# A change to a kernel

A Trainium2 kernel in raw Bass. Each change is traced through the code before it is run; then its result is given, and at the end why.

## The inputs

From the reference program:

~~~python
kernel_name = 'mk_adaln_d1_jaxref_r8_c929d4'
~~~

The reference program's inputs, by name, type and shape:

~~~text
L0_attn_x: float32 [16, 256, 128]
L0_attn_ln1_w: float32 [128]
L0_attn_Wq: float32 [128, 128]
L0_attn_Wk: float32 [128, 128]
L0_attn_Wv: float32 [128, 128]
L0_attn_rel_bias: float32 [32, 16]
L0_attn_scale: float32 [16]
L0_attn_Wo: float32 [128, 128]
L0_attn_ln2_w: float32 [128]
L0_attn_W1: float32 [128, 512]
L0_attn_W2: float32 [512, 128]
L0_ffn_gate_w: float32 [32, 128]
L0_ffn_w1: float32 [32, 128, 96]
L0_ffn_w3: float32 [32, 128, 96]
L0_ffn_w2: float32 [32, 96, 128]
L0_ffn_e_bias: float32 [32]
L0_c: float32 [16, 128]
L0_wmod: float32 [128, 768]
~~~

## The kernel

This version passes the check below. Parts that the changes do not touch are left out, as marked.

~~~python
from contextlib import ExitStack
import numpy as np
import concourse.bass as bass
from concourse import mybir
ALU = mybir.AluOpType
ACT = mybir.ActivationFunctionType
F32 = mybir.dt.float32
BF16 = mybir.dt.bfloat16
I32 = mybir.dt.int32
U32 = mybir.dt.uint32
AX_X = mybir.AxisListType.X
RMAX = bass.bass_isa.ReduceOp.max
P = 128
NB, SEQ, D = 16, 256, 128
TPB = SEQ // P
NT = NB * TPB
H, HD = 16, 8
HID = 512
NBUCKET, MAXDIST = 32, 128
NE, TOPK, INNER = 32, 4, 96
LN_EPS, RMS_EPS, KQ_EPS = 1e-5, 1e-6, 1e-6
MASKED = -1e30
SAFE = 80.0
RL = 3 * P
UNITS = H // 2
HW = SEQ + P
UW = 2 * HW
SLOT = 64
REGION = NB * SEQ + P
DUMMY = NE * REGION
XTILES = NT * TOPK + NE
XG = 4
XSTEPS = XTILES // XG
GROUP = 4
S_A, S_B = 0, 2
PRE, CTX = 4, 6
def bucket_one_hot():
    out = np.zeros((NBUCKET, RL), np.float32)
    exact = NBUCKET // 2
    for d in range(1, SEQ):
        if d < exact:
            n = d
        else:
            big = np.log(np.float32(d) / np.float32(exact)) / np.float32(np.log(MAXDIST / exact))
            n = min(exact + int(np.float32(big * np.float32(NBUCKET - exact))), NBUCKET - 1)
        out[n, d + P - 1] = 1.0
    return out
def build(nc, x, ln1_w, Wq, Wk, Wv, rel_bias, scale, Wo, ln2_w, W1, W2, gate_w, w1, w3, w2, e_bias, c, wmod,
          onehot, out):
    ctx = ExitStack()
    with ctx:
        def sb(name, shape, dt=F32):
            return ctx.enter_context(nc.sbuf_tensor(name, shape, dt))
        def sem(name):
            return ctx.enter_context(nc.semaphore(name))
        def dram(name, shape):
            return nc.dram_tensor(name, shape, F32, kind="Internal").ap()
# ... lines 58 to 62 left out
        ident = sb("ident", [P, P])
        identb = sb("identb", [P, P], BF16)
        tri = sb("tri", [P, P], BF16)
        onesb = sb("onesb", [P, P], BF16)
# ... lines 67 to 71 left out
        w1s = sb("w1s", [P, HID])
        w2s = sb("w2s", [P, HID // P, D])
# ... lines 74 to 76 left out
        gateT = sb("gateT", [P, NE])
# ... lines 78 to 89 left out
        X = sb("X", [P, NT, D])
        Y = sb("Y", [P, NT, D])
        BIAS = sb("BIAS", [P, UNITS, UW])
# ... lines 93 to 100 left out
        XH = sb("XH", [P, TPB, D])
# ... lines 102 to 104 left out
        QKN = sb("QKN", [P, 2 * TPB * P])
        QKR = sb("QKR", [P, 2 * TPB * P])
        sq = QKR
        SLOTS = sb("SLOTS", [P, 2, TPB * H, SLOT], BF16)
        QKT = [sb(f"QKT{i}", [P, 2, UNITS, SEQ], BF16) for i in range(2)]
        V = [sb(f"V{i}", [P, TPB, H, 32]) for i in range(2)]
        NARG = 2 * TPB * H + TPB
# ... lines 112 to 116 left out
        L = [sb(f"L{i}", [P, UW]) for i in range(2)]
        LM = sb("LM", [P, UW])
        PR = [sb(f"PR{i}", [P, UW]) for i in range(4)]
        YT = sb("YT", [P, H // 4, SEQ])
        rden = sb("rden", [P, TPB, H])
        YN = sb("YN", [P, TPB, D])
        YNT = sb("YNT", [P, SEQ])
        mT = [YT[:, 2 * i, :] for i in range(2)]
        YS = [YT[:, 2 * i + 1, :].rearrange("p (t d) -> p t d", t=TPB) for i in range(2)]
        hid = [sb(f"hid{i}", [P, HID // P, SEQ]) for i in range(2)]
# ... lines 127 to 133 left out
        H2T = [PR[i][:, SEQ:2 * SEQ] for i in range(2)]
# ... lines 135 to 139 left out
        OH = sb("OH", [P, TPB, TOPK, NE])
        OHT = sb("OHT", [P, TPB, TOPK, NE])
        maskb = sb("maskb", [P, TPB, NE], BF16)
        seen = sb("seen", [P, NE], BF16)
# ... lines 144 to 147 left out
        mean_g = sb("mean_g", [P, GROUP * TPB])
        rstd_g = sb("rstd_g", [P, GROUP * TPB])
        var_g = sb("var_g", [P, GROUP * TPB])
        tg = [sb(f"tg{i}", [P, GROUP * TPB]) for i in range(3)]
        IDX = sb("IDX", [P, NT * TOPK])
        RK = sb("RK", [P, NT * TOPK])
        WT = sb("WT", [P, NT * TOPK])
# ... lines 155 to 165 left out
        POS = sb("POS", [P, NT * TOPK], I32)
        BIG = V[0][:, :, :, :].rearrange("p t h s -> p (t h s)")
# ... lines 168 to 171 left out
        aa = [QKN[:, 0:XG * INNER], QKR[:, 0:XG * INNER]]
        aT = [hid[1][:, 0:2, :].rearrange("p a b -> p (a b)"), YT[:, 2:4, :].rearrange("p a b -> p (a b)")]
        yo = [hid[1][:, 2:4, :].rearrange("p a b -> p (a b)"), YT[:, 0:2, :].rearrange("p a b -> p (a b)")]
        gidx = [sb(f"gidx{i}", [P, TOPK], I32) for i in range(2)]
        G = [SLOTS[:, i, :, :].rearrange("p a b -> p (a b)").bitcast(F32)[:, 0:TOPK * D]
             .rearrange("p (k d) -> p k d", k=TOPK) for i in range(2)]
        acc = [sb(f"acc{i}", [P, D]) for i in range(2)]
        PS = ctx.enter_context(nc.psum_tensor("PS", [P, 8, 512], F32))
        names = """ld_c ld_x ld_w ld_b ld_e pool_c pool_s pool_n credit
            sc_act sc_dve sc_pe md_pe md_dve wr_mod ld_mod gt_pe gt_dve dr_pe dr_dve wr_dist rep_dist ld_bias bias0
            dve_s ln_ready flag_ready x_stats
            xh_ready xt_done hT_ready qkv_done sq_done ss_ready rs_done v_ready qn_done parts slots_ready qkt_done
            qkt_act qkt_dve qk_done l_ready g_max g_in g_dve exp_done pv_done yt_ready o2_done o3_done o4_done
            ynt_ready o5_done y_ready
            c_s ys_staged m_t m_tev m_hid relu_act relu_dve m_z z_done x_done
            m_s rt_s rg_s h2_free h2_ready r_t r_tev r_lg r_th r_mask r_rank r_evac pos_ready
            d_s cnt_pe zero_ready zero_done x_meta x_rows0 x_rows1 x_rows2 x_rows3 sc_done tv_pe tv_ready rows_ready t_ready w_free
            xt_pe xt_ev gu_pe sg_act a_dve at_pe at_act y_pe y_ev yst y_free pos_all settled hr_ready
            idx_in gsem0 gsem1 acc_s acc_ready g_free ost0 ost1 e_s scat0 scat1 pool_g""".split()
        s = {n: sem(n) for n in names}
        block = ctx.enter_context(nc.Block())
        def bank(b, n=512, m=0):
            return PS[:, b, m:m + n]
        def settle(eng):
            eng.sem_inc(s["settled"], 1)
        class Steps:
            def __init__(self, eng, name, start=0, alone=False):
                self.eng, self.sem, self.n, self.at, self.alone = eng, s[name], start, 0, alone
            def __call__(self, ins):
                ins.then_inc(self.sem, 1)
                self.n += 1
                return ins
            def wait(self):
                self.eng.wait_ge(self.sem, self.at + self.n)
                if self.alone:
                    settle(self.eng)
        def rsqrt(eng, step, y, a, t1, t2, fused=True):
# ... lines 209 to 224 left out
        def mean_var(dve, step, n=NT, mean=mean, var=var, tmp=rstd, st1=st1, st2=st2):
            step.wait()
            step(dve.tensor_tensor(st1[:, 0:n], stats[:, 0:n, 1], stats[:, 0:n, 4], ALU.add))
            step(dve.tensor_tensor(st2[:, 0:n], stats[:, 0:n, 1], stats[:, 0:n, 4], ALU.subtract))
            step(dve.tensor_tensor(tmp[:, 0:n], stats[:, 0:n, 2], stats[:, 0:n, 5], ALU.add))
            step.wait()
            step(dve.tensor_scalar(mean[:, 0:n], st1[:, 0:n], 0.5, None, ALU.mult))
            step(dve.scalar_tensor_tensor(st2[:, 0:n], st2[:, 0:n], 0.25, st2[:, 0:n], ALU.mult, ALU.mult))
            step.wait()
            step(dve.scalar_tensor_tensor(var[:, 0:n], tmp[:, 0:n], 1.0 / D, st2[:, 0:n], ALU.mult, ALU.add))
        def load_many(engine, table, at, top):
            return nc.values_load_multi_w_load_instructions(table[:, bass.ds(at, 8)], engines=[engine], min_val=0,
                                                            max_val=top)[1]
        def row_stats(dve, step, src):
            for n in range(NT):
                last = dve.bn_stats(stats[:, n, :], src[:, n, :])
            step(last)
        def tok(buf, b, t=0, n=1):
            return buf[:, bass.ds(b * TPB + t, n), :]
        def tok1(buf, b, t):
            return tok(buf, b, t).rearrange("p a d -> p (a d)")
        @block.sync
        def _(sp):
# ... lines 248 to 269 left out
            for h in range(H):
                for n, w in ((0, SEQ), (1, P)):
                    src = bass.AP(dist_rep.tensor, h * P * RL + P - 1, [[RL - 1, P], [1, w]])
                    at = (h % 2) * HW + (SEQ if n else 0)
                    sp.dma_start(BIAS[:, h // 2, at:at + w], src).then_inc(s["ld_bias"], 16)
            sp.wait_ge(s["md_dve"], 2)
            sp.dma_start(mod_rows, mrow[:, :, :].rearrange("b m d -> b (m d)")).then_inc(s["wr_mod"], 16)
# ... lines 277 to 295 left out
            def load_pair(i, buf):
                rows = load_many(mybir.EngineType.SP, rows_of, i * XG, DUMMY)
                for j in range(2 * XG):
                    sp.dma_start(xg[buf + j // XG][:, (j % XG) * P:(j % XG + 1) * P],
                                 xs[bass.ds(rows[j], P), :]).then_inc(s[f"x_rows{buf + j // XG}"], 16)
# ... lines 301 to 319 left out
        def _(pool):
# ... lines 321 to 349 left out
            STEPS_N = 15
# ... lines 351 to 366 left out
            def h_copy(b, par):
                pool.wait_ge(s["o5_done"], b + 1)
                settle(pool)
                pool.wait_ge(s["hT_ready"], b + 1)
                settle(pool)
                pool.tensor_copy(hR[par][:, :], hT[par][:, :]).then_inc(s["hr_ready"], 1)
            def row_max(b, units):
                with pool.If(big == 1):
                    for u in units:
                        pool.wait_ge(s["g_in"], b * UNITS + u + 1)
                        settle(pool)
                        pool.partition_all_reduce(LM[:, :], L[u % 2][:, :], P, RMAX).then_inc(s["g_max"], 1)
            def sequence(b, par, last=False):
                if not last:
                    norms(b + 1)
                row_max(b, range(0, 2))
                if not last:
                    h_copy(b + 1, 1 - par)
                row_max(b, range(2, UNITS))
# ... lines 386 to 392 left out
            sequence(NB - 1, 1, last=True)
            def scatter(g, first=False):
                for j in range(GROUP):
                    b = g * GROUP + j
                    pool.wait_ge(s["pos_ready"], b + 1)
                    settle(pool)
                    for t in range(TPB):
# ... lines 400 to 404 left out
                    if not first or j > 0:
                        pool.wait_ge(s[f"scat{(j + 1) % 2}"], (g * GROUP + j + 1) // 2 * (TPB * TOPK * 16))
                        pool.sem_inc(s["h2_free"], 1)
            pool.sem_inc(s["h2_free"], GROUP)
# ... lines 409 to 434 left out
        def _(act):
# ... lines 436 to 441 left out
            def make_hT(b, par):
                act.wait_ge(s["xt_done"], b + 1 + 1)
                act.wait_ge(s["hr_ready"], b + 1)
                a, c0 = modT[:, bass.ds(b + NB, 1)], modT[:, bass.ds(b, 1)]
                act.activation(hT[par][:, :], bank(CTX, SEQ, SEQ), ACT.Identity, bias=c0, scale=a)
                act.activation(hsq[:, :], bank(CTX, SEQ, SEQ), ACT.Square, bias=c0, scale=a).then_inc(s["hT_ready"], 1)
            def squares(b):
                act.wait_ge(s["qkv_done"], b + 1)
                act.activation(sq[:, :].rearrange("p (q t d) -> p t q d", q=2, t=TPB),
                               PS[:, PRE:PRE + TPB, 0:2 * D].rearrange("p t (q d) -> p t q d", q=2),
                               ACT.Square).then_inc(s["sq_done"], 1)
            def values(b, par):
                act.wait_ge(s["qn_done"], b + 1)
                for t in range(TPB):
                    last = act.activation(V[par][:, t, :, 0:HD],
                                          bank(PRE + t, D, 2 * D).rearrange("p (h d) -> p h d", h=H),
                                          ACT.Identity, scale=rs[:, 2 * TPB * H + t:2 * TPB * H + t + 1])
                last.then_inc(s["v_ready"], 1)
            def qk_half(b, par, qk):
                act.wait_ge(s["qkt_done"], b * 4 + 2 * qk + 1)
                act.activation(QKT[par][:, qk, :, 0:P], bank(PRE).bitcast(BF16).rearrange("p (u t) -> p u t", u=UNITS),
                               ACT.Copy).then_inc(s["qkt_act"], 1)
            def exp(b, u):
                act.wait_ge(s["l_ready"], b * UNITS + u + 1 + 2)
                if u % 2 == 0:
                    act.wait_ge(s["pv_done"], b * 4 + u // 2 + 1)
                act.activation(PR[u % 4][:, :], L[u % 2][:, :], ACT.Exp).then_inc(s["exp_done"], 1)
            def context(b, half):
                act.wait_ge(s["pv_done"], b * 4 + 2 * half + 2 + 2)
                act.activation(YT[:, 2 * half:2 * half + 2, :].rearrange("p g t -> p (g t)"), bank(CTX + half),
                               ACT.Copy).then_inc(s["yt_ready"], 1)
            def yn_T(b):
                act.wait_ge(s["o4_done"], b + 1)
                act.activation(YNT[:, :], bank(CTX, SEQ), ACT.Copy).then_inc(s["ynt_ready"], 1)
            def y_out(b):
                act.wait_ge(s["o5_done"], b + 1 + 2)
                act.activation(tok(Y, b, 0, TPB), bank(CTX + 1, SEQ).rearrange("p (t d) -> p t d", t=TPB),
                               ACT.Copy).then_inc(s["y_ready"], 1)
            def sequence(b, par, first=False, last=False, last_two=False):
                exp(b, 0)
                exp(b, 1)
# ... lines 483 to 514 left out
                b = two * 2 + 1
                sequence(b, 1)
                sequence(b + 1, 0)
            sequence(NB - 3, 1)
            sequence(NB - 2, 0, last_two=True)
            sequence(NB - 1, 1, last=True, last_two=True)
            yn_T(NB - 1)
            y_out(NB - 1)
            def group(g, mlp=True, route=True):
                for j in range(GROUP):
                    m, r, par = g * GROUP + j, (g - 1) * GROUP + j, j % 2
                    if mlp:
                        act.wait_ge(s["m_t"], m + 1)
                        act.activation(mT[par], bank(0, SEQ), ACT.Copy).then_inc(s["m_tev"], 1)
                    if route:
                        act.wait_ge(s["r_t"], r + 1)
                        act.activation(H2T[par], bank(4, SEQ), ACT.Copy).then_inc(s["r_tev"], 1)
                    if mlp:
                        act.wait_ge(s["m_hid"], m + 1)
                        act.activation(hid[par][:, 0:2, :].rearrange("p c t -> p (c t)"), bank(1),
                                       ACT.Relu).then_inc(s["relu_act"], 1)
                    if route:
                        act.wait_ge(s["r_lg"], r + 1)
                        act.activation(th[:, :, :].rearrange("p t e -> p (t e)"), bank(5, TPB * NE),
                                       ACT.Tanh, scale=0.5).then_inc(s["r_th"], 1)
            group(0, route=False)
            with act.Fori(1, NB // GROUP) as g:
                group(g)
            group(NB // GROUP, mlp=False)
            def silu(i, par):
                act.wait_ge(s["gu_pe"], i + 1)
                act.wait_ge(s["a_dve"], i + 1)
                act.activation(sg[par].rearrange("p (a b i) -> p a b i", a=2, b=2),
                               PS[:, 2 + 2 * par:4 + 2 * par, 0:4 * INNER]
                               .rearrange("p a (b g i) -> p a b g i", b=2, g=2)[:, :, :, 0, :],
                               ACT.Silu).then_inc(s["sg_act"], 1)
            def a_T(i, par):
                act.wait_ge(s["at_pe"], i + 1)
                act.wait_ge(s["y_pe"], i + 1)
                act.activation(aT[par][0:INNER, :], PS[0:INNER, 2 + 2 * par, :], ACT.Copy).then_inc(s["at_act"], 1)
            act.sem_inc(s["at_act"], 2)
            with act.Fori(0, XSTEPS // 2) as two:
# ... lines 557 to 562 left out
        def _(pe):
# ... lines 564 to 567 left out
            pe.wait_ge(s["sc_dve"], 1)
            pe.transpose(bank(0, NB), cth[:, :], ident[0:NB, 0:NB]).then_inc(s["sc_pe"], 1)
            pe.wait_ge(s["sc_dve"], 2)
            wm = modb[:, 0:2, :, :].rearrange("p a b d -> p (a b d)")
# ... lines 572 to 576 left out
            pe.wait_ge(s["ld_w"], 16 * 11)
            pe.transpose(bank(4, NE), gate[:, :], ident[0:NE, 0:NE]).then_inc(s["gt_pe"], 1)
            pe.wait_ge(s["gt_dve"], 1)
            def x_T(b, first=False):
                pe.wait_ge(s["xh_ready"], b + 1)
                if not first:
                    pe.wait_ge(s["hT_ready"], b)
                for t in range(TPB):
                    last = pe.transpose(bank(CTX, P, SEQ + t * P), XH[:, t, :], ident[:, :])
                last.then_inc(s["xt_done"], 1)
            def qkv(b, par):
                pe.wait_ge(s["hT_ready"], b + 1)
                pe.wait_ge(s["qkt_act"], 2 * b + 2)
                pe.wait_ge(s["qkt_dve"], 2 * b + 2)
                for t in range(TPB):
                    pe.matmul(bank(PRE + t, 3 * D), hT[par][:, t * P:(t + 1) * P], wqkv[:, :], start=True, stop=True)
                    last = pe.matmul(bank(PRE + t, 1, 3 * D), hsq[:, t * P:(t + 1) * P], ones[:, :], start=True, stop=True)
                last.then_inc(s["qkv_done"], 1)
# ... lines 595 to 607 left out
            def scores(b, par, u):
                if u == 0:
                    pe.wait_ge(s["qkt_act"], 2 * b + 2 + 2)
                    pe.wait_ge(s["qkt_dve"], 2 * b + 2 + 2)
                pe.wait_ge(s["l_ready"], b * UNITS + u + 1)
                at = S_A if u % 2 == 0 else S_B
                for j in range(2):
                    r = slice(SLOT * j, SLOT * j + 6 * HD)
                    pe.matmul(bank(at + j, SEQ), QKT[par][r, 1, u, 0:P], QKT[par][r, 0, u, :], start=True, stop=True)
                    last = pe.matmul(bank(at + j, P, SEQ), QKT[par][r, 1, u, P:SEQ], QKT[par][r, 0, u, P:SEQ],
                                     start=True, stop=True)
                last.then_inc(s["qk_done"], 1)
            def products(b, par, g, h_done=None):
# ... lines 621 to 635 left out
                pe.matmul(dst[:, 0:1], V[par][:, 1, 4 * g:4 * g + 4, :].rearrange("p h d -> p (h d)"), ones[:, :],
                          start=False, stop=True, skip_group_check=True).then_inc(s["pv_done"], 1)
            def ctx_T(b):
                pe.wait_ge(s["yt_ready"], 2 * b + 2)
                for t in range(TPB):
                    for g in range(H // 4):
                        last = pe.transpose(bank(CTX + t, P, g * P), YT[:, g, t * P:(t + 1) * P], ident[:, :])
                last.then_inc(s["o2_done"], 1)
            def yn_T(b):
                pe.wait_ge(s["o3_done"], b + 1)
                for t in range(TPB):
                    last = pe.transpose(bank(CTX, P, t * P), YN[:, t, :], ident[:, :])
                last.then_inc(s["o4_done"], 1)
            def y_out(b, par):
                pe.wait_ge(s["ynt_ready"], b + 1 + 1)
                pe.wait_ge(s["hr_ready"], b + 1 + 2)
                for t in range(TPB):
                    cols = slice(t * P, (t + 1) * P)
                    pe.matmul(bank(CTX + 1, P, t * P), YNT[:, cols], wo[:, :], start=True, stop=False)
                    last = pe.matmul(bank(CTX + 1, P, t * P), hR[par][:, cols], ident[:, :], start=False, stop=True)
                last.then_inc(s["o5_done"], 1)
            def sequence(b, par, first=False, last=False, last_two=False):
                scores(b, par, 0)
                scores(b, par, 1)
# ... lines 660 to 694 left out
                sequence(b + 1, 0)
            sequence(NB - 3, 1)
            sequence(NB - 2, 0, last_two=True)
            sequence(NB - 1, 1, last=True, last_two=True)
            ctx_T(NB - 1)
            yn_T(NB - 1)
            y_out(NB - 1, 1)
            pe.wait_ge(s["y_ready"], NB + 1)
            def group(g, mlp=True, route=True):
                for j in range(GROUP):
                    m, r, par = g * GROUP + j, (g - 1) * GROUP + j, j % 2
                    if mlp:
                        pe.wait_ge(s["ys_staged"], m + 1)
                        for t in range(TPB):
                            last = pe.transpose(bank(0, P, t * P), YS[par][:, t, :], ident[:, :])
                        last.then_inc(s["m_t"], 1)
                    if route:
                        pe.wait_ge(s["h2_ready"], r + 1)
                        for t in range(TPB):
                            last = pe.transpose(bank(4, P, t * P), H2[j][:, t, :], ident[:, :])
                        last.then_inc(s["r_t"], 1)
                    if mlp:
                        pe.wait_ge(s["m_tev"], m + 1)
                        for ch in range(HID // P):
                            last = pe.matmul(bank(1 + ch // 2, SEQ, (ch % 2) * SEQ), w1s[:, ch * P:(ch + 1) * P],
                                             mT[par], start=True, stop=True)
                        last.then_inc(s["m_hid"], 1)
                    if route:
                        pe.wait_ge(s["r_tev"], r + 1)
                        for t in range(TPB):
                            last = pe.matmul(bank(5, NE, t * NE), H2T[par][:, t * P:(t + 1) * P], gateT[:, :],
                                             start=True, stop=True)
                        last.then_inc(s["r_lg"], 1)
                    if mlp:
                        pe.wait_ge(s["relu_act"], m + 1)
                        pe.wait_ge(s["relu_dve"], m + 1)
                        pe.wait_ge(s["z_done"], m + 1)
                        for t in range(TPB):
                            for ch in range(HID // P):
                                last = pe.matmul(bank(3, P, t * P), hid[par][:, ch, t * P:(t + 1) * P], w2s[:, ch, :],
                                                 start=(ch == 0), stop=(ch == HID // P - 1))
                        last.then_inc(s["m_z"], 1)
                    if route:
                        pe.wait_ge(s["r_mask"], r + 1)
                        pe.matmul(bank(6, NE), tri[:, :], maskb[:, 0, :], start=True, stop=False)
                        pe.matmul(bank(6, NE), onesb[:, :], seen[:, :], start=False, stop=True)
                        pe.matmul(bank(6, NE, NE), tri[:, :], maskb[:, 1, :], start=True, stop=False)
                        pe.matmul(bank(6, NE, NE), onesb[:, :], maskb[:, 0, :], start=False, stop=False)
                        pe.matmul(bank(6, NE, NE), onesb[:, :], seen[:, :], start=False, stop=True).then_inc(s["r_rank"], 1)
            group(0, route=False)
            with pe.Fori(1, NB // GROUP) as g:
                group(g)
            group(NB // GROUP, mlp=False)
            pe.wait_ge(s["pos_ready"], NB)
            pe.matmul(bank(0, NE), onesb[:, :], seen[:, :], start=True, stop=True).then_inc(s["cnt_pe"], 1)
            pe.wait_ge(s["tv_ready"], 1)
            for j in range(4):
                last = pe.matmul(PS[0:1, 1, j * P:(j + 1) * P], tv[:, j:j + 1], ident[:, :], start=True, stop=True)
            last.then_inc(s["tv_pe"], 1)
            pe.wait_ge(s["t_ready"], 1)
# ... lines 755 to 757 left out
            def rows_T(i, buf, turn):
                pe.wait_ge(s[f"x_rows{buf}"], 16 * XG * (turn + 1))
                pe.wait_ge(s["xt_ev"], i + 1)
                for j in range(XG):
                    last = pe.transpose(bank(buf % 2, P, j * P), xg[buf][:, j * P:(j + 1) * P], ident[:, :])
                last.then_inc(s["xt_pe"], 1)
            def gate_up(i, par, experts):
                pe.wait_ge(s["xt_ev"], i + 1 + 2)
                pe.wait_ge(s["a_dve"], i + 1)
                pe.wait_ge(s["at_act"], i + 1)
                settle(pe)
                for j, e in enumerate(experts):
                    last = pe.matmul(bank(2 + 2 * par + j // 2, 2 * INNER, (j % 2) * 2 * INNER),
                                     xgT[par][:, j * P:(j + 1) * P], w13[:, bass.ds(e * (2 * INNER), 2 * INNER)],
                                     start=True, stop=True)
                last.then_inc(s["gu_pe"], 1)
            def a_T(i, par):
                pe.wait_ge(s["a_dve"], i + 1 + 2)
                for j in range(XG):
                    last = pe.transpose(PS[0:INNER, 2 + 2 * par, j * P:(j + 1) * P], aa[par][:, j * INNER:(j + 1) * INNER],
                                        ident[:, :])
                last.then_inc(s["at_pe"], 1)
            def down(i, par, experts):
                pe.wait_ge(s["at_act"], i + 1 + 2)
                pe.wait_ge(s["y_ev"], i + 1)
                settle(pe)
                for j, e in enumerate(experts):
                    last = pe.matmul(bank(6 + par, P, j * P), aT[par][0:INNER, j * P:(j + 1) * P], w2f[:, bass.ds(e * D, D)],
                                     start=True, stop=True)
                last.then_inc(s["y_pe"], 1)
# ... lines 788 to 802 left out
        def _(dve):
# ... lines 804 to 806 left out
            dve.sem_inc(s["z_done"], 1)
# ... lines 808 to 848 left out
            dve.memset(qscale[0:1, 0, :], 0.0)
            dve.tensor_copy(gateT[:, :], bank(4, NE)).then_inc(s["gt_dve"], 1)
            dve.wait_ge(s["pool_c"], 1)
            st(dve.memset(nt1[0:32, 0:32], 0.0))
# ... lines 853 to 877 left out
            def x_hat(b):
                dve.wait_ge(s["xt_done"], b + 1)
                for t in range(TPB):
                    last = dve.tensor_scalar(XH[:, t, :], tok1(X, b, t), mean[:, bass.ds(b * TPB + t, 1)],
                                              rstd[:, bass.ds(b * TPB + t, 1)], ALU.subtract, ALU.mult)
                last.then_inc(s["xh_ready"], 1)
            def sums(b):
                dve.wait_ge(s["sq_done"], b + 1)
                dve.tensor_reduce(nt1[:, 0:nqk], sq[:, :].rearrange("p (n d) -> p n d", d=HD), AX_X, ALU.add)
                dve.tensor_scalar(arg[:, nqk:], PS[:, PRE:PRE + TPB, 3 * D], 1.0 / D, RMS_EPS, ALU.mult, ALU.add
                                  ).then_inc(s["ss_ready"], 1)
            def normalize_qk(b):
                dve.wait_ge(s["rs_done"], b + 1)
                for t in range(TPB):
                    last = dve.tensor_tensor(
                        QKN[:, :].rearrange("p (q t h d) -> p q t h d", q=2, t=TPB, h=H)[:, :, t, :, :],
                        bank(PRE + t, 2 * D).rearrange("p (q h d) -> p q h d", q=2, h=H),
                        rs[:, 0:nqk].rearrange("p (q t h) -> p q t h", q=2, t=TPB)[:, :, t, :].unsqueeze(3)
                        .to_broadcast([P, 2, H, HD]), ALU.mult)
                last.then_inc(s["qn_done"], 1)
            def slot(qk, at, n=1, every=1):
                v = SLOTS[:, qk, :, :].rearrange("p th (n e) -> p th n e", e=HD)
                return v[:, :, at:at + every * (n - 1) + 1:every, :]
            def split(b):
                dve.wait_ge(s["qn_done"], b + 1)
                qn, qr = ([v[:, qk * SEQ:(qk + 1) * SEQ].rearrange("p (th d) -> p th d", d=HD) for qk in range(2)]
                          for v in (QKN, QKR))
                def copies(v, n):
                    return v.unsqueeze(2).to_broadcast([P, TPB * H, n, HD])
                dve.tensor_copy(slot(0, 0, 3), copies(qn[0], 3)).then_inc(s["parts"], 1)
                dve.tensor_copy(slot(1, 1, 3, 2), copies(qn[1], 3)).then_inc(s["parts"], 1)
                dve.wait_ge(s["parts"], b * 6 + 1)
                dve.tensor_tensor(qr[0], qn[0], slot(0, 0)[:, :, 0, :], ALU.subtract).then_inc(s["parts"], 1)
                dve.wait_ge(s["parts"], b * 6 + 2)
                dve.tensor_tensor(qr[1], qn[1], slot(1, 1)[:, :, 0, :], ALU.subtract).then_inc(s["parts"], 1)
                dve.wait_ge(s["parts"], b * 6 + 3)
                dve.tensor_copy(slot(0, 3, 2), copies(qr[0], 2)).then_inc(s["parts"], 1)
                dve.wait_ge(s["parts"], b * 6 + 4)
                dve.tensor_copy(slot(1, 2, 2, 2), copies(qr[1], 2)).then_inc(s["parts"], 1)
                dve.wait_ge(s["parts"], b * 6 + 5)
                dve.tensor_tensor(slot(0, 5)[:, :, 0, :], qr[0], slot(0, 3)[:, :, 0, :], ALU.subtract
                                  ).then_inc(s["slots_ready"], 1)
                dve.wait_ge(s["parts"], b * 6 + 6)
                dve.tensor_tensor(slot(1, 0)[:, :, 0, :], qr[1], slot(1, 2)[:, :, 0, :], ALU.subtract
                                  ).then_inc(s["slots_ready"], 1)
            def qk_half(b, par, qk):
                dve.wait_ge(s["qkt_done"], b * 4 + 2 * qk + 2)
                dve.tensor_copy(QKT[par][:, qk, :, P:SEQ], bank(PRE + 1).bitcast(BF16).rearrange("p (u t) -> p u t", u=UNITS)
                                ).then_inc(s["qkt_dve"], 1)
# ... lines 927 to 931 left out
                def plus_bias():
                    return dve.tensor_tensor(L[u % 2][:, :].rearrange("p (j w) -> p j w", j=2), PS[:, at:at + 2, 0:HW],
                                             BIAS[:, u, :].rearrange("p (j w) -> p j w", j=2), ALU.add)
# ... lines 935 to 945 left out
            def normalize(b):
                dve.wait_ge(s["o2_done"], b + 1)
                v = PS[:, CTX:CTX + TPB, :].rearrange("p t (h s) -> p t h s", s=32)
                dve.reciprocal(rden[:, :, :], v[:, :, :, HD]).then_inc(s["c_s"], 1)
                dve.wait_ge(s["c_s"], b + 1)
                dve.tensor_tensor(YN[:, :, :].rearrange("p t (h d) -> p t h d", d=HD), v[:, :, :, 0:HD],
                                  rden[:, :, :].unsqueeze(3).to_broadcast([P, TPB, H, HD]), ALU.mult).then_inc(s["o3_done"], 1)
            def sequence(b, par, first=False, last=False, last_two=False):
                if not last:
                    sums(b + 1)
# ... lines 956 to 991 left out
            st.wait()
            st(dve.tensor_tensor(st1[:, :], mean[:, :], mean[:, :], ALU.mult))
            st.wait()
            st(dve.scalar_tensor_tensor(var[:, :], st1[:, :], RMS_EPS, var[:, :], ALU.add, ALU.add))
            st.wait()
            rsqrt(dve, st, rstd[:, :], var[:, :], st1[:, :], st2[:, :])
            st.wait()
            dve.wait_ge(s["ld_mod"], 16)
            dve.memset(zeros, 0.0).then_inc(s["zero_ready"], 1)
            STEPS_M, STEPS_R, STEPS_G = 4, 15, 17
            def stage(b, par):
                dve.tensor_scalar(YS[par], tok(Y, b, 0, TPB), 0.0, None, ALU.add).then_inc(s["ys_staged"], 1)
            def relu(b, par):
                dve.wait_ge(s["m_hid"], b + 1)
                dve.tensor_scalar(hid[par][:, 2:4, :].rearrange("p c t -> p (c t)"), bank(2), 0.0, None,
                                  ALU.max).then_inc(s["relu_dve"], 1)
            def mlp_out(b, j):
                step = Steps(dve, "m_s")
                step.at = b * STEPS_M
                dve.wait_ge(s["m_z"], b + 1)
                for t in range(TPB):
                    last = dve.scalar_tensor_tensor(zt[:, t, :], bank(3, P, t * P), rstd[:, bass.ds(b * TPB + t, 1)],
                                                    YS[j % 2][:, t, :], ALU.mult, ALU.add)
                last.then_inc(s["z_done"], 1)
                dve.wait_ge(s["z_done"], b + 1 + 1)
                step(dve.tensor_tensor(zt[:, :, :], zt[:, :, :], modb[:, bass.ds(b, 1), 0, :].to_broadcast([P, TPB, D]),
                                       ALU.mult))
                step.wait()
                step(dve.tensor_tensor(tok(X, b, 0, TPB), tok(X, b, 0, TPB), zt[:, :, :], ALU.add))
                step.wait()
                settle(dve)
                for t in range(TPB):
                    step(dve.bn_stats(stats[:, j * TPB + t, :], tok1(X, b, t)))
                step.wait()
                assert step.n == STEPS_M, step.n
            def group_stats(g):
                step = Steps(dve, "rg_s")
                step.at = g * STEPS_G
                mean_var(dve, step, GROUP * TPB, mean_g, var_g, tg[0], tg[1], tg[2])
                step.wait()
                step(dve.tensor_scalar(var_g[:, :], var_g[:, :], LN_EPS, None, ALU.add))
                step.wait()
                rsqrt(dve, step, rstd_g[:, :], var_g[:, :], tg[1][:, :], tg[2][:, :])
                step.wait()
                assert step.n == STEPS_G, step.n
            def modulated(b, j):
                step = Steps(dve, "rt_s")
                step.at = b * STEPS_R
                dve.wait_ge(s["h2_free"], b + 1)
                for t in range(TPB):
                    c_ = j * TPB + t
                    last = dve.tensor_scalar(H2[j][:, t, :], tok1(X, b, t), mean_g[:, c_:c_ + 1], rstd_g[:, c_:c_ + 1],
                                             ALU.subtract, ALU.mult)
                step(last)
                step.wait()
                step(dve.tensor_tensor(H2[j], H2[j], modb[:, bass.ds(b, 1), 2, :].to_broadcast([P, TPB, D]), ALU.mult))
                step.wait()
                dve.tensor_tensor(H2[j], H2[j], modb[:, bass.ds(b, 1), 1, :].to_broadcast([P, TPB, D]),
                                  ALU.add).then_inc(s["h2_ready"], 1)
            ids = nt1[:, 0:TPB * TOPK]
            oht = OHT[:, :, :, :].rearrange("p t k e -> p (t k) e")
            def pick(b):
                step = Steps(dve, "rt_s", start=2)
                step.at = b * STEPS_R
                dve.wait_ge(s["r_th"], b + 1)
                step(dve.tensor_scalar(score[:, :, :], th[:, :, :], 0.5, 0.5, ALU.mult, ALU.add))
                step.wait()
                step(dve.tensor_tensor(sel[:, :, :], score[:, :, :], ebias[:, :].unsqueeze(1).to_broadcast([P, TPB, NE]), ALU.add))
                step.wait()
                settle(dve)
                for t in range(TPB):
                    last = dve.max(top[:, t, :], sel[:, t, :])
                step(last)
                step.wait()
                settle(dve)
                for t in range(TPB):
                    last = dve.max_index(topi[:, t, :], top[:, t, :], sel[:, t, :])
                step(last)
                step.wait()
                step(dve.tensor_copy(ids.rearrange("p (t k) -> p t k", t=TPB), topi[:, :, 0:TOPK]))
                step.wait()
                oh = OH[:, :, :, :].rearrange("p t k e -> p (t k) e")
                step(dve.tensor_tensor(oh, iota_e[:, :].unsqueeze(1).to_broadcast([P, TPB * TOPK, NE]),
                                       ids.unsqueeze(2).to_broadcast([P, TPB * TOPK, NE]), ALU.is_equal))
                step.wait()
                dve.tensor_reduce(maskb[:, :, :], OH[:, :, :, :].rearrange("p t k e -> p t e k"), AX_X, ALU.max
                                  ).then_inc(s["r_mask"], 1)
                dve.tensor_scalar(IDX[:, bass.ds(b * TPB * TOPK, TPB * TOPK)], ids, 0.0, None, ALU.add)
                step(dve.tensor_tensor(OHT[:, :, :, :], OH[:, :, :, :],
                                       score[:, :, :].unsqueeze(2).to_broadcast([P, TPB, TOPK, NE]), ALU.mult))
                step.wait()
                step(dve.tensor_reduce(rk[:, :], oht, AX_X, ALU.add))
                step.wait()
                step(dve.tensor_reduce(wsum[:, :], rk[:, :].rearrange("p (t k) -> p t k", t=TPB), AX_X, ALU.add))
                step.wait()
                step(dve.reciprocal(wsum[:, :], wsum[:, :]))
                step.wait()
                dve.tensor_tensor(WT[:, bass.ds(b * TPB * TOPK, TPB * TOPK)].rearrange("p (t k) -> p t k", t=TPB),
                                  rk[:, :].rearrange("p (t k) -> p t k", t=TPB),
                                  wsum[:, :].unsqueeze(2).to_broadcast([P, TPB, TOPK]), ALU.mult)
                assert step.n == STEPS_R - 3, step.n
            def place(b, j):
                step = Steps(dve, "rt_s", start=STEPS_R - 3)
                step.at = b * STEPS_R
                dve.wait_ge(s["r_rank"], b + 1)
                step(dve.tensor_tensor(OHT[:, :, :, :], OH[:, :, :, :],
                                       bank(6, TPB * NE).rearrange("p (t e) -> p t e", t=TPB).unsqueeze(2)
                                       .to_broadcast([P, TPB, TOPK, NE]), ALU.mult))
                step(dve.tensor_tensor(seen[:, :], seen[:, :], maskb[:, 0, :], ALU.add))
                step.wait()
                dve.tensor_tensor(seen[:, :], seen[:, :], maskb[:, 1, :], ALU.add)
                step(dve.tensor_reduce(rk[:, :], oht, AX_X, ALU.add))
                step.wait()
                dve.tensor_scalar(RK[:, bass.ds(b * TPB * TOPK, TPB * TOPK)], rk[:, :], 0.0, None, ALU.add)
                dve.scalar_tensor_tensor(posi[j][:, :], ids, float(REGION), rk[:, :], ALU.mult, ALU.add
                                         ).then_inc(s["pos_ready"], 1)
                assert step.n == STEPS_R, step.n
            def group(g, mlp=True, route=True):
                for j in range(GROUP):
                    m, r = g * GROUP + j, (g - 1) * GROUP + j
                    if mlp:
                        stage(m, j % 2)
                    if route:
                        modulated(r, j)
                    if mlp:
                        relu(m, j % 2)
                    if route:
                        pick(r)
                    if mlp:
                        mlp_out(m, j)
                    if route:
                        place(r, j)
                if mlp:
                    group_stats(g)
            group(0, route=False)
            with dve.Fori(1, NB // GROUP) as g:
                group(g)
            group(NB // GROUP, mlp=False)
            dve.wait_ge(s["cnt_pe"], 1)
            st(dve.tensor_copy(cnt[:, :], bank(0, NE)))
# ... lines 1132 to 1162 left out
            NPK = NT * TOPK // 4
# ... lines 1164 to 1175 left out
            def rows_ev(i, par):
                dve.wait_ge(s["xt_pe"], i + 1)
                dve.tensor_copy(xgT[par], bank(par)).then_inc(s["xt_ev"], 1)
            def act_mul(i, par):
                dve.wait_ge(s["sg_act"], i + 1)
                dve.tensor_tensor(aa[par].rearrange("p (a b i) -> p a b i", a=2, b=2),
                                  sg[par].rearrange("p (a b i) -> p a b i", a=2, b=2),
                                  PS[:, 2 + 2 * par:4 + 2 * par, 0:4 * INNER]
                                  .rearrange("p a (b g i) -> p a b g i", b=2, g=2)[:, :, :, 1, :],
                                  ALU.mult).then_inc(s["a_dve"], 1)
            def y_evac(i, par):
                dve.wait_ge(s["y_pe"], i + 1 + 2)
                dve.wait_ge(s["y_free"], i + 1)
                dve.tensor_copy(yo[par], bank(6 + par)).then_inc(s["y_ev"], 1)
# ... lines 1190 to 1219 left out
NAMES = ["x", "ln1_w", "Wq", "Wk", "Wv", "rel_bias", "scale", "Wo", "ln2_w", "W1", "W2", "gate_w", "w1", "w3", "w2",
         "e_bias", "c", "wmod"]
def kernel(L0_attn_x, L0_attn_ln1_w, L0_attn_Wq, L0_attn_Wk, L0_attn_Wv, L0_attn_rel_bias, L0_attn_scale,
# ... lines 1223 to 1231 left out
    for name, value in zip(NAMES + ["onehot"], values):
        a = np.ascontiguousarray(value)
        arrays[f"in_{name}"] = a
        args.append(nc.dram_tensor(f"in_{name}", a.shape, mybir.dt.from_np(a.dtype), kind="ExternalInput").ap())
    out = nc.dram_tensor("out", (NB, SEQ, D), F32, kind="ExternalOutput").ap()
# ... lines 1237 to 1240 left out
~~~

## The check

Each version is built for the chip and then run in the instruction-level simulator with its race detector on. The run must end, and the outputs must be finite and agree with the reference within bounds. A version can fail by a data race, a semaphore race, a deadlock, NaN or inf, wrong values, a read of memory that it has not written, or a refusal by the build. The simulator fills memory that was never written with NaN and refuses most reads of bytes that still belong to an earlier tile. The race detector takes semaphore waits and drains, with what follows from them, as order. Queue order serves between TensorE's matmuls and transposes, except in the row-tile case below; on another engine it does not order a compute instruction's write after an earlier compute instruction's read, whatever the distance. It also counts as data races, when nothing orders them, two engines on one PSUM bank and 32-partition quadrant, reads included; two matmuls from different row tiles of one tiling mode into one bank and quadrant; and two Pool instructions in which different Q7 cores both read or both write the same 16 partitions, the cores being counted from each operand's start partition. A wait on an engine's compute instruction covers its earlier compute instructions. Most reads of SBUF or PSUM bytes last written under another tensor's name are refused, padding included.

## Change 1, to the kernel above

~~~diff
--- before.py
+++ after.py
@@ -521,22 +521,26 @@
             yn_T(NB - 1)
             y_out(NB - 1)
             def group(g, mlp=True, route=True):
+                m0, r0 = g * GROUP, (g - 1) * GROUP
+                def begin(j):
+                    if mlp:
+                        act.wait_ge(s["m_t"], m0 + j + 1)
+                        act.activation(mT[j % 2], bank(0, SEQ), ACT.Copy).then_inc(s["m_tev"], 1)
+                    if route:
+                        act.wait_ge(s["r_t"], r0 + j + 1)
+                        act.activation(H2T[j % 2], bank(4, SEQ), ACT.Copy).then_inc(s["r_tev"], 1)
+                begin(0)
                 for j in range(GROUP):
-                    m, r, par = g * GROUP + j, (g - 1) * GROUP + j, j % 2
                     if mlp:
-                        act.wait_ge(s["m_t"], m + 1)
-                        act.activation(mT[par], bank(0, SEQ), ACT.Copy).then_inc(s["m_tev"], 1)
-                    if route:
-                        act.wait_ge(s["r_t"], r + 1)
-                        act.activation(H2T[par], bank(4, SEQ), ACT.Copy).then_inc(s["r_tev"], 1)
-                    if mlp:
-                        act.wait_ge(s["m_hid"], m + 1)
-                        act.activation(hid[par][:, 0:2, :].rearrange("p c t -> p (c t)"), bank(1),
+                        act.wait_ge(s["m_hid"], m0 + j + 1)
+                        act.activation(hid[j % 2][:, 0:2, :].rearrange("p c t -> p (c t)"), bank(1),
                                        ACT.Relu).then_inc(s["relu_act"], 1)
                     if route:
-                        act.wait_ge(s["r_lg"], r + 1)
+                        act.wait_ge(s["r_lg"], r0 + j + 1)
                         act.activation(th[:, :, :].rearrange("p t e -> p (t e)"), bank(5, TPB * NE),
                                        ACT.Tanh, scale=0.5).then_inc(s["r_th"], 1)
+                    if j + 1 < GROUP:
+                        begin(j + 1)
             group(0, route=False)
             with act.Fori(1, NB // GROUP) as g:
                 group(g)
@@ -701,46 +705,62 @@
             y_out(NB - 1, 1)
             pe.wait_ge(s["y_ready"], NB + 1)
             def group(g, mlp=True, route=True):
-                for j in range(GROUP):
-                    m, r, par = g * GROUP + j, (g - 1) * GROUP + j, j % 2
+                m0, r0 = g * GROUP, (g - 1) * GROUP
+                def begin(j):
                     if mlp:
-                        pe.wait_ge(s["ys_staged"], m + 1)
+                        pe.wait_ge(s["ys_staged"], m0 + j + 1)
                         for t in range(TPB):
-                            last = pe.transpose(bank(0, P, t * P), YS[par][:, t, :], ident[:, :])
+                            last = pe.transpose(bank(0, P, t * P), YS[j % 2][:, t, :], ident[:, :])
                         last.then_inc(s["m_t"], 1)
                     if route:
-                        pe.wait_ge(s["h2_ready"], r + 1)
+                        pe.wait_ge(s["h2_ready"], r0 + j + 1)
                         for t in range(TPB):
                             last = pe.transpose(bank(4, P, t * P), H2[j][:, t, :], ident[:, :])
                         last.then_inc(s["r_t"], 1)
+                def hidden(j):
+                    pe.wait_ge(s["m_tev"], m0 + j + 1)
+                    for ch in range(HID // P):
+                        last = pe.matmul(bank(1 + ch // 2, SEQ, (ch % 2) * SEQ), w1s[:, ch * P:(ch + 1) * P],
+                                         mT[j % 2], start=True, stop=True)
+                    last.then_inc(s["m_hid"], 1)
+                def logits(j):
+                    pe.wait_ge(s["r_tev"], r0 + j + 1)
+                    for t in range(TPB):
+                        last = pe.matmul(bank(5, NE, t * NE), H2T[j % 2][:, t * P:(t + 1) * P], gateT[:, :],
+                                         start=True, stop=True)
+                    last.then_inc(s["r_lg"], 1)
+                def mlp_out(j):
+                    pe.wait_ge(s["relu_act"], m0 + j + 1)
+                    pe.wait_ge(s["relu_dve"], m0 + j + 1)
+                    pe.wait_ge(s["z_done"], m0 + j + 1)
+                    for t in range(TPB):
+                        for ch in range(HID // P):
+                            last = pe.matmul(bank(3, P, t * P), hid[j % 2][:, ch, t * P:(t + 1) * P], w2s[:, ch, :],
+                                             start=(ch == 0), stop=(ch == HID // P - 1))
+                    last.then_inc(s["m_z"], 1)
+                def ranks(j):
+                    pe.wait_ge(s["r_mask"], r0 + j + 1)
+                    pe.matmul(bank(6, NE), tri[:, :], maskb[:, 0, :], start=True, stop=False)
+                    pe.matmul(bank(6, NE), onesb[:, :], seen[:, :], start=False, stop=True)
+                    pe.matmul(bank(6, NE, NE), tri[:, :], maskb[:, 1, :], start=True, stop=False)
+                    pe.matmul(bank(6, NE, NE), onesb[:, :], maskb[:, 0, :], start=False, stop=False)
+                    pe.matmul(bank(6, NE, NE), onesb[:, :], seen[:, :], start=False, stop=True).then_inc(s["r_rank"], 1)
+                begin(0)
+                if route:
+                    logits(0)
+                if mlp:
+                    hidden(0)
+                for j in range(GROUP):
                     if mlp:
-                        pe.wait_ge(s["m_tev"], m + 1)
-                        for ch in range(HID // P):
-                            last = pe.matmul(bank(1 + ch // 2, SEQ, (ch % 2) * SEQ), w1s[:, ch * P:(ch + 1) * P],
-                                             mT[par], start=True, stop=True)
-                        last.then_inc(s["m_hid"], 1)
+                        mlp_out(j)
+                    if j + 1 < GROUP:
+                        begin(j + 1)
+                        if mlp:
+                            hidden(j + 1)
                     if route:
-                        pe.wait_ge(s["r_tev"], r + 1)
-                        for t in range(TPB):
-                            last = pe.matmul(bank(5, NE, t * NE), H2T[par][:, t * P:(t + 1) * P], gateT[:, :],
-                                             start=True, stop=True)
-                        last.then_inc(s["r_lg"], 1)
-                    if mlp:
-                        pe.wait_ge(s["relu_act"], m + 1)
-                        pe.wait_ge(s["relu_dve"], m + 1)
-                        pe.wait_ge(s["z_done"], m + 1)
-                        for t in range(TPB):
-                            for ch in range(HID // P):
-                                last = pe.matmul(bank(3, P, t * P), hid[par][:, ch, t * P:(t + 1) * P], w2s[:, ch, :],
-                                                 start=(ch == 0), stop=(ch == HID // P - 1))
-                        last.then_inc(s["m_z"], 1)
-                    if route:
-                        pe.wait_ge(s["r_mask"], r + 1)
-                        pe.matmul(bank(6, NE), tri[:, :], maskb[:, 0, :], start=True, stop=False)
-                        pe.matmul(bank(6, NE), onesb[:, :], seen[:, :], start=False, stop=True)
-                        pe.matmul(bank(6, NE, NE), tri[:, :], maskb[:, 1, :], start=True, stop=False)
-                        pe.matmul(bank(6, NE, NE), onesb[:, :], maskb[:, 0, :], start=False, stop=False)
-                        pe.matmul(bank(6, NE, NE), onesb[:, :], seen[:, :], start=False, stop=True).then_inc(s["r_rank"], 1)
+                        ranks(j)
+                        if j + 1 < GROUP:
+                            logits(j + 1)
             group(0, route=False)
             with pe.Fori(1, NB // GROUP) as g:
                 group(g)
@@ -1107,14 +1127,19 @@
                                          ).then_inc(s["pos_ready"], 1)
                 assert step.n == STEPS_R, step.n
             def group(g, mlp=True, route=True):
+                m0, r0 = g * GROUP, (g - 1) * GROUP
+                def begin(j):
+                    if mlp:
+                        stage(m0 + j, j % 2)
+                    if route:
+                        modulated(r0 + j, j)
+                begin(0)
                 for j in range(GROUP):
-                    m, r = g * GROUP + j, (g - 1) * GROUP + j
-                    if mlp:
-                        stage(m, j % 2)
-                    if route:
-                        modulated(r, j)
+                    m, r = m0 + j, r0 + j
                     if mlp:
                         relu(m, j % 2)
+                    if j + 1 < GROUP:
+                        begin(j + 1)
                     if route:
                         pick(r)
                     if mlp:
~~~

### Trace

1. The hunks, in order.
- ACT `group`: adds `m0, r0` and `begin(j)` (the `mT`/bank 0 and `H2T`/bank 4 evacuations). `begin(j + 1)` now follows Relu(j) and Tanh(j). Semaphores m_t, m_tev, r_t, r_tev, m_hid, relu_act, r_lg, r_th.
- PE `group`: splits the body into `begin`, `hidden`, `logits`, `mlp_out`, `ranks`. Prologue is begin(0), logits(0), hidden(0); trip j is mlp_out(j), begin(j+1), hidden(j+1), ranks(j), logits(j+1). Banks 0 to 6; buffers YS, H2, mT, H2T, hid, maskb, seen.
- DVE `group`: `begin(j)` is `stage` plus `modulated`. Prologue is begin(0); trip j is relu(j), begin(j+1), pick(j), mlp_out(j), place(j). Buffers YS, H2, OH, X; semaphores ys_staged, h2_free, h2_ready, rt_s, m_s, z_done, pos_ready.

2. Operands: every instruction keeps its old operands; only order and index spelling change (`m0 + j` for `m`, `j % 2` for `par`). No allocation and no new operand form is added, so legality and space are untouched.

3. group(0, route=False), m0 = 0: can the three engines interlock? DVE: stage(0) gives ys_staged 1; relu(0) waits m_hid 1; stage(1) gives ys_staged 2; mlp_out(0) waits m_z 1. PE: begin(0) waits ys_staged 1 and gives m_t 1; hidden(0) waits m_tev 1 and gives m_hid 1; mlp_out(0) waits relu_act 1, relu_dve 1 and z_done 1. The last is met by `dve.sem_inc(s["z_done"], 1)`. It gives m_z 1, then begin(1) waits ys_staged 2, already due after relu(0). ACT: m_tev 1, relu_act 1, then waits m_t 2. Every wait has a supplier earlier in the other queues. At j = 3 `if j + 1 < GROUP` drops the lookahead on all three engines. The group ends with group_stats(0).

4. Are banks 0 to 3 safe in that order? Bank 0: begin(j+1) writes it after hidden(j) waited m_tev j+1, so ACT has read it. Banks 1 and 2: hidden(j+1) follows mlp_out(j), which waits relu_act and relu_dve j+1. Bank 3: mlp_out(j+1) waits z_done j+2, which with the seed of 1 means DVE's evacuation of j. All closed by semaphores.

5. Are the two-deep buffers safe? stage(2) writes YS[0] before mlp_out(1). YS[0] was last read by PE's transposes of 0 and by DVE's mlp_out(0). The first is covered by relu(1)'s wait on m_hid 2, a later PE instruction; the second by `dve.wait_ge(s["z_done"], b + 1 + 1)` inside mlp_out(0). mT[0] is rewritten at m = 2 after m_t 3, later on PE than hidden(0). hid[0] is rewritten after m_hid 3, later on PE than mlp_out(0). All closed.

6. Counted semaphores on DVE: which names are shared by parts whose order changed? `m_s` is used only by mlp_out, with `step.at = b * STEPS_M`; mlp_outs still run in order, 4 increments each. `rg_s` is used only by group_stats. `rt_s` is used by three parts: `modulated` (start 0), `pick` (start=2) and `place` (start=STEPS_R - 3), all with `step.at = b * STEPS_R` and STEPS_R = 15. Those offsets describe a single stream: modulated 2, pick 10, place 3, for one b, then the next b. The asserts `step.n == STEPS_R - 3` and `step.n == STEPS_R` confirm 2 + 10 + 3 = 15.

7. Does the new DVE order still produce that stream? Take group(1), the first trip of `dve.Fori(1, NB // GROUP)`: m0 = 4, r0 = 0.
- begin(0): stage(4, 0), then modulated(0, 0). h2_free ≥ 1 is met by `pool.sem_inc(s["h2_free"], GROUP)`. `step(last)` brings rt_s to 1 and the wait is for 0 + 1. The tensor_tensor multiply brings it to 2 and the wait is for 2. The add gives h2_ready 1.
- relu(4, 0): waits m_hid 5. PE begin(0) has ys_staged 5 and h2_ready 1; logits(0) has r_tev 1 from ACT; hidden(0) has m_tev 5. Met.
- begin(1): stage(5, 1), then modulated(1, 1). h2_free ≥ 2 is met, as the seed is 4. `step.at` is 15. `step(last)` brings rt_s to 3, and the following `step.wait()` is `wait_ge(rt_s, 15 + 1)`, that is 16.

8. Can anything else bring rt_s from 3 to 16? The missing 13 increments are the 10 of pick(0) and the 3 of place(0). In `group` these now stand after begin(1) on the same DVE program, behind the wait for 16. Each engine has one instruction stream, as the Trainium skill states on its architecture page, and DVE's queue is strict FIFO, so nothing behind the wait can run ahead of it. The only printed `Steps` on "rt_s" are the three DVE ones, and in the passing kernel their asserted count of 15 per b accounts exactly for the whole semaphore, so no further supplier fits: an extra increment would let waits pass early.

9. Could the build's static asserts stop it first? modulated carries no assert; pick and place assert `step.n`, which depends on their own starts and not on call order. They pass, so the kernel can still be traced into instructions.

10. What do the other engines do at that point? PE runs mlp_out(0) of group 1 (z_done ≥ 5 holds: 1 + 4), then in begin(1) transposes on ys_staged 6 and stops at h2_ready ≥ 2, which needs the end of modulated(1, 1). ACT runs relu and Tanh for j = 0 and its bank 0 copy for j = 1, then stops at r_t ≥ 2. Pool's scatter waits pos_ready ≥ 1, which place(0) gives. Nobody breaks the DVE wait.

11. Is a race met before the stall? modulated(1, 1) writes H2[1] before pick(0), but H2[1] has no earlier printed user in the routing phase. The definition of H2 is among omitted lines, so an alias cannot be ruled out by text alone, though group 0 has ended by then. Bank 4 is written for j = 0 only, bank 5 once, and `th` once; nothing is reused. The rt_s wait at 16 is not met by wrong increments either: it is not met at all.

12. Weighing: group 0 is sound, and the bank and buffer rotations on PE and ACT close. The rt_s numbering is broken by moving modulated(r+1) ahead of pick(r) and place(r), and this stops DVE on the first routed group on every schedule, at value 3 against a wait of 16. The forecast is a deadlock.

Verdict before the run: it deadlocks (chance of passing: 2 in 100).

### Result

The version deadlocked.

~~~text
DeadlockException: Deadlock detected!
simulate(): machine quiescent with 45 timeline(s) still parked — deadlock:
  core 0 I-121: parked on SemWait { wait: SyncWait { sync_type: semaphore, id: 191, ant_name: Some("rows_ready"), wait_mode: sem_ge_imm, wait_value: Some(1), wait_reg: None }, receive_overhead_ns: 0 }
  core 0 I-1278: parked on SemWait { wait: SyncWait { sync_type: semaphore, id: 178, ant_name: Some("pos_ready"), wait_mode: sem_ge_imm, wait_value: Some(1), wait_reg: None }, receive_overhead_ns: 8 }
  core 0 I-2063: parked on SemWait { wait: SyncWait { sync_type: semaphore, id: 171, ant_name: Some("r_t"), wait_mode: sem_ge_reg, wait_value: None, wait_reg: Some("Activation_tmp_2060") }, receive_overhead_ns: 8 }
  core 0 I-3291: parked on SemWait { wait: SyncWait { sync_type: semaphore, id: 170, ant_name: Some("h2_ready"), wait_mode: sem_ge_reg, wait_value: None, wait_reg: Some("PE_tmp_3288") }, receive_overhead_ns: 29 }
[cut]
~~~

## Trying a fix

Steps 6 to 8 found it: "rt_s" stands at 3 while `modulated(1, 1)` waits for 16. So "h2_ready" parks at PE, "r_t" at ACT, and "pos_ready" for 1. The message is cut before any rt_s line. `modulated` needs a count of its own.

~~~diff
--- before.py
+++ after.py
@@ -185,5 +185,5 @@
             ynt_ready o5_done y_ready
             c_s ys_staged m_t m_tev m_hid relu_act relu_dve m_z z_done x_done
-            m_s rt_s rg_s h2_free h2_ready r_t r_tev r_lg r_th r_mask r_rank r_evac pos_ready
+            m_s rt_s h2_s rg_s h2_free h2_ready r_t r_tev r_lg r_th r_mask r_rank r_evac pos_ready
             d_s cnt_pe zero_ready zero_done x_meta x_rows0 x_rows1 x_rows2 x_rows3 sc_done tv_pe tv_ready rows_ready t_ready w_free
             xt_pe xt_ev gu_pe sg_act a_dve at_pe at_act y_pe y_ev yst y_free pos_all settled hr_ready
@@ -1019,5 +1019,5 @@
             dve.wait_ge(s["ld_mod"], 16)
             dve.memset(zeros, 0.0).then_inc(s["zero_ready"], 1)
-            STEPS_M, STEPS_R, STEPS_G = 4, 15, 17
+            STEPS_M, STEPS_H, STEPS_R, STEPS_G = 4, 2, 13, 17
             def stage(b, par):
                 dve.tensor_scalar(YS[par], tok(Y, b, 0, TPB), 0.0, None, ALU.add).then_inc(s["ys_staged"], 1)
@@ -1056,6 +1056,6 @@
                 assert step.n == STEPS_G, step.n
             def modulated(b, j):
-                step = Steps(dve, "rt_s")
-                step.at = b * STEPS_R
+                step = Steps(dve, "h2_s")
+                step.at = b * STEPS_H
                 dve.wait_ge(s["h2_free"], b + 1)
                 for t in range(TPB):
@@ -1072,5 +1072,5 @@
             oht = OHT[:, :, :, :].rearrange("p t k e -> p (t k) e")
             def pick(b):
-                step = Steps(dve, "rt_s", start=2)
+                step = Steps(dve, "rt_s")
                 step.at = b * STEPS_R
                 dve.wait_ge(s["r_th"], b + 1)
~~~

`modulated` counts 2 per b on `h2_s`; `pick` and `place` count 10 + 3 = 13 on `rt_s`, and each stream keeps its own order. The early `h2_free` wait for r + 2 needs only `pos_ready` r - 1, already given. Bank and buffer reuse still closes through waits. One more semaphore should fit. The remaining risk is a left-out user of `rt_s` or a hidden alias of `H2`. Chance of passing: 88 in 100.

The patched version passed the check.

The pass confirms that `h2_s` at 2 per b and `rt_s` at 13 per b fit the new issue order. It cures the fault, adds no order beyond the data's and gives up no overlap; the patched version was not run on a chip. One forecast phrase is wrong: "needs only" `pos_ready` r - 1 leaves out Pool's printed wait on `scat` before each later `h2_free` increment. The risks named for `rt_s` and `H2` were guesses at left-out lines.

## Why change 1 failed

The rule comes from the code: a cumulative wait must not need increments issued behind it on its own engine. Before the change, `modulated`, `pick` and `place` of one b all ran before those of the next, so one count with `step.at = b * STEPS_R` matched the issue order. The Trainium skill's architecture page gives each engine one instruction stream, so a chip would hang too (not run).

The trace in hindsight. Steps 6 to 8 decided it, and they hold. The definition of `H2` is left out, as step 11 says, and the forecast of a deadlock did not rest on it. The patched version keeps the same early `begin(j + 1)`, so its pass agrees with what steps 4 and 5 say of bank reuse, YS, mT and hid, and under the check it closes the doubt about `H2` in step 11.

To carry over. When a software-pipelining change moves one part of an iteration ahead of the previous iteration's other parts, recount every cumulative semaphore that those parts share: an offset such as `b * STEPS_R` assumes the old issue order, and asserts on each part's own count do not test it.
